# A change to a kernel

A Trainium2 kernel in Tile for eight cores. Each change is traced through the code before it is run; then its result is given, and at the end why.

## The inputs

From the reference program:

~~~python
kernel_name = 'mk_seq_postln_d1_jaxref_r4_a90ee1'
~~~

The reference program's inputs, by name, type and shape, before any split over the cores:

~~~text
L0_attn_x: bfloat16 [1, 4096, 512]
L0_attn_Wq: bfloat16 [2048, 512]
L0_attn_Wk: bfloat16 [512, 512]
L0_attn_Wv: bfloat16 [512, 512]
L0_attn_Wo: bfloat16 [512, 2048]
L0_ffn_SU_ug: bfloat16 [512]
L0_ffn_SU_dp: bfloat16 [2048]
L0_ffn_Wscale_ug: bfloat16 [4096]
L0_ffn_Wscale_dp: bfloat16 [512]
L0_ffn_W_up: bfloat16 [2048, 512]
L0_ffn_W_gate: bfloat16 [2048, 512]
L0_ffn_W_down: bfloat16 [512, 2048]
~~~

## The kernel

This version passes the check below.

~~~python
import numpy as np
import ml_dtypes
import concourse.bass as bass
import concourse.tile as tile
from concourse import mybir
BF = mybir.dt.bfloat16
F32 = mybir.dt.float32
ALU = mybir.AluOpType
ACT = mybir.ActivationFunctionType
ALL = ("core_a", "core_b", "hbm")
GROUP = [list(range(8))]
def input_shard_spec():
    return {
        "L0_attn_x": (None, ALL, None),
        "L0_attn_Wq": (ALL, None),
        "L0_attn_Wo": (None, ALL),
        "L0_ffn_Wscale_dp": (ALL,),
        "L0_ffn_W_up": (ALL, None),
        "L0_ffn_W_gate": (ALL, None),
        "L0_ffn_W_down": (ALL, None),
    }
def _hadamard(n):
    h = np.array([[1.0]])
    while h.shape[0] < n:
        h = np.block([[h, h], [h, -h]])
    return h
def _tables():
    bf = ml_dtypes.bfloat16
    ident = np.eye(128)
    h128 = _hadamard(128)
    t4 = np.kron(np.eye(32), _hadamard(4))
    t16 = np.kron(np.eye(8), _hadamard(16))
    kk = np.arange(128)
    mask = np.tile((kk[:, None] <= kk[None, :]).astype(np.float64), (1, 4))
    consts = np.concatenate([ident, h128, t4, t16, mask], axis=1).astype(bf)
    inv = 1.0 / 10000.0 ** (np.arange(0, 128, 2, dtype=np.float32) / 128)
    ang = np.arange(4096, dtype=np.float32)[:, None] * inv.astype(np.float32)
    cos = np.concatenate([np.cos(ang), np.cos(ang)], 1).T
    sin = np.concatenate([-np.sin(ang), np.sin(ang)], 1).T
    rope = np.stack([cos, sin], 1).reshape(128, 2, 8, 512).transpose(2, 0, 1, 3)
    rope = np.ascontiguousarray(rope).astype(bf)
    pre = np.zeros((8, 128, 7, 128))
    for r in range(8):
        for s in range(r):
            pre[r, :, s, :] = np.eye(128)
    return consts, rope, pre.astype(bf)
def kernel(tc, ins, outs):
    nc = tc.nc
    out = outs[0]
    consts_np, rope_np, pre_np = _tables()
    d_const = nc.inline_tensor(consts_np, "k_consts")
    d_rope = nc.inline_tensor(rope_np, "k_rope")
    d_pre = nc.inline_tensor(pre_np, "k_pre")
    pid = nc.sync.partition_id()
    x = ins["L0_attn_x"]
    EPS = 1e-6
    LN_EPS = 1e-5
    PE = mybir.EngineType.PE
    def after(inst, *deps, sync=True):
        cls = mybir.DependencyClass.Sync if sync else mybir.DependencyClass.NoSync
        for d in deps:
            tc.add_manual_dep(
                inst.ins, d.ins.name, mybir.DependencyInfo(cls, mybir.DependencyReason.DATA), reason="order"
            )
    from contextlib import ExitStack
    with ExitStack() as st:
        P = st.enter_context(tc.sbuf_pool(name="per", bufs=1))
        W2 = st.enter_context(tc.sbuf_pool(name="tmp", bufs=2))
        A3 = st.enter_context(tc.sbuf_pool(name="att", bufs=3))
        PS = st.enter_context(tc.psum_pool(name="ps", bufs=4))
        PS2 = st.enter_context(tc.psum_pool(name="ps2", bufs=2))
        def ptile(shape, dt, name):
            return P.tile(shape, dt, name=name)
        ident_t = ptile([128, 128], BF, "ident")
        consts = ptile([128, 896], BF, "consts")
        rope = ptile([128, 2, 512], BF, "rope")
        preI = ptile([128, 7, 128], BF, "preI")
        x_nat = ptile([128, 4, 512], BF, "x_nat")
        xT = ptile([128, 4, 512], BF, "xT")
        kfT = ptile([128, 4, 512], BF, "kfT")
        va = ptile([128, 4, 4, 130], BF, "va")
        Sj = ptile([128, 4, 4, 130], BF, "Sj")
        s_tot = ptile([128, 520], BF, "s_tot")
        kf = ptile([128, 4, 4, 128], BF, "kf")
        x1 = kf[:].rearrange("p a b c -> p a (b c)")
        x1T = xT
        neghalf = ptile([128, 1], F32, "neghalf")
        WQ = ptile([128, 8, 1024], BF, "WQ")
        WO = ptile([128, 8, 1024], BF, "WO")
        WUG = ptile([128, 8, 2048], BF, "WUG")
        WD = ptile([128, 8, 1024], BF, "WD")
        S_all = ptile([128, 8, 520], BF, "S_all")
        kvw = ptile([128, 16, 512], BF, "kvw")
        Yv = [WQ[:, :, 0:512], WQ[:, :, 512:1024], kvw[:, 0:8, :], kvw[:, 8:16, :]]
        nat52 = ptile([64, 128], BF, "nat52")
        fsc = ptile([128, 52], F32, "fsc")
        fcg = ptile([128, 16], F32, "fcg")
        fcu = ptile([128, 16], F32, "fcu")
        fsu = ptile([128, 4], F32, "fsu")
        q_cm = ExitStack()
        N = q_cm.enter_context(tc.sbuf_pool(name="nat", bufs=1))
        QT = q_cm.enter_context(tc.sbuf_pool(name="qtmp", bufs=4))
        wk_nat, wv_nat, wkT, wvT = (kvw[:, 4 * i : 4 * i + 4, :] for i in range(4))
        wq_nat = N.tile([128, 2, 512], BF, name="wq_nat")
        shq = N.tile([128, 1024], BF, name="shq")
        wo_nat = N.tile([128, 4, 256], BF, name="wo_nat")
        wu_nat = N.tile([128, 8, 128], BF, name="wu_nat")
        wg_nat = N.tile([128, 8, 128], BF, name="wg_nat")
        wd_nat = wq_nat[:].rearrange("p a (b c) -> p (a b) c", b=4)
        sho = shq
        shug = N.tile([128, 2048], BF, name="shug")
        shd = wo_nat[:].rearrange("p a b -> p (a b)")
        v_wd = N.tile([128, 64], BF, name="v_wd")
        cc = st.enter_context(
            tc.collective(
                replica_groups=GROUP,
                shared_outs=[t[:] for t in (WQ, WO, WUG, WD, S_all, kvw)],
                sems=9,
            )
        )
        sems = list(cc.sems)
        def gather(dst, src, sem, dep=()):
            inc = cc.remote_dma_broadcast_einops(dst, src, remote_sem=sem, repeat="R p f -> S p R f")
            for d in dep:
                after(cc.last_trigger, d)
            cc.wait_inc(sem, inc, acquire=[dst])
            return cc.last_trigger
        wsc = ins["L0_ffn_Wscale_ug"]
        def bcast(ap, n):
            return ap.rearrange("(o n) -> o n", o=1).broadcast_to([128, n])
        def flat_p(ap):
            return ap.rearrange("(c p) -> c p", p=128)
        nc.sync.dma_start(out=ident_t[:], in_=d_const[:, 0:128])
        nc.scalar.dma_start(out=wq_nat[:], in_=ins["L0_attn_Wq"].rearrange("(j p) f -> p j f", p=128))
        nc.sync.dma_start(out=x_nat[:], in_=x[0].rearrange("(j p) f -> p j f", p=128))
        nc.scalar.dma_start(out=wk_nat, in_=ins["L0_attn_Wk"].rearrange("(j p) f -> p j f", p=128))
        nc.sync.dma_start(out=rope[:], in_=d_rope[bass.ds(pid, 1)].rearrange("o p t f -> (o p) t f"))
        def load_wv():
            return nc.sync.dma_start(out=wv_nat, in_=ins["L0_attn_Wv"].rearrange("(j p) f -> p j f", p=128))
        def load_fold(t, n):
            flat = ins[n].rearrange("a (c p) -> (a c) p", p=128)
            nc.sync.dma_start(out=t, in_=flat.rearrange("(g q) p -> q g p", q=128))
        def load_late(i):
            if i == 0:
                nc.sync.dma_start(out=wo_nat[:], in_=ins["L0_attn_Wo"].rearrange("(j p) f -> p j f", p=128))
            elif i == 1:
                nc.sync.dma_start(out=consts[:], in_=d_const[:, 128:1024])
                nc.sync.dma_start(out=nat52[0:32, :], in_=flat_p(wsc[:]))
                nc.sync.dma_start(out=nat52[32:48, :], in_=flat_p(ins["L0_ffn_SU_dp"][:]))
                nc.sync.dma_start(out=nat52[48:52, :], in_=flat_p(ins["L0_ffn_SU_ug"][:]))
            elif i == 2:
                nc.sync.dma_start(out=preI[:], in_=d_pre[bass.ds(pid, 1)].rearrange("o p s e -> (o p) s e"))
                nc.sync.dma_start(out=v_wd[:], in_=bcast(ins["L0_ffn_Wscale_dp"][:], 64))
            elif i == 3:
                load_fold(wu_nat[:], "L0_ffn_W_up")
            elif i == 4:
                load_fold(wg_nat[:], "L0_ffn_W_gate")
            elif i == 5:
                load_fold(wd_nat, "L0_ffn_W_down")
        ident = ident_t[:]
        h128 = consts[:, 0:128]
        t4 = consts[:, 128:256]
        t16 = consts[:, 256:384]
        mask = consts[:, 384:896]
        cos = rope[:, 0, :]
        sin = rope[:, 1, :]
        nc.gpsimd.memset(va[:, :, :, 128:130], 1.0)
        nc.gpsimd.memset(neghalf[:], -0.5)
        def mm():
            return PS.tile([128, 512], F32, name="mm")
        def transpose_to(dst, blocks, eng):
            pt = PS.tile([128, 1024], BF, name="mm")
            for i, b in enumerate(blocks):
                nc.tensor.transpose(pt[:, i * 128 : (i + 1) * 128], b, ident)
            src = pt[:, : 128 * len(blocks)]
            return nc.vector.tensor_copy(dst, src) if eng == "v" else nc.scalar.copy(dst, src)
        st.enter_context(tc.manual_schedule(engines={PE, mybir.EngineType.SP}))
        for half in range(2):
            transpose_to(
                shq[:].rearrange("p (k r) -> p k r", k=4)[:, 2 * half : 2 * half + 2, :],
                [wq_nat[:, j, k * 128 : (k + 1) * 128] for k in (2 * half, 2 * half + 1) for j in range(2)],
                "sv"[half],
            )
        wq_sent = gather(WQ[:], shq[:], sems[0])
        def to_t(src, dst):
            r = []
            for half in range(2):
                ks = (2 * half, 2 * half + 1)
                r.append(
                    transpose_to(
                        dst[:, 2 * half : 2 * half + 2, :],
                        [src[:, j, k * 128 : (k + 1) * 128] for k in ks for j in range(4)],
                        "sv"[half],
                    )
                )
            return r
        to_t(x_nat, xT)
        after(load_wv(), wq_sent)
        to_t(wk_nat, wkT)
        late_i = [0]
        def feature_map(raw, dst, pool_cos):
            t1 = QT.tile([128, 2, 512], BF, name="t1")
            rot = QT.tile([128, 2, 512], BF, name="rot")
            cb = cos.unsqueeze(1).broadcast_to([128, 2, 512])
            sb = sin.unsqueeze(1).broadcast_to([128, 2, 512])
            nc.sync.dma_start(out=rot[0:64], in_=raw[64:128])
            swap = nc.sync.dma_start(out=rot[64:128], in_=raw[0:64])
            load_late(late_i[0])
            late_i[0] += 1
            (nc.gpsimd if pool_cos else nc.vector).tensor_tensor(t1[:], raw[:], cb, ALU.mult)
            nc.vector.tensor_tensor(rot[:], rot[:], sb, ALU.mult)
            nc.vector.tensor_tensor(t1[:], t1[:], rot[:], ALU.add)
            nc.scalar.activation(rot[:], t1[:], ACT.Exp)
            nc.gpsimd.tensor_scalar(raw[:], t1[:], 1.0, 1.0, ALU.mult, ALU.add)
            nc.vector.tensor_scalar(rot[:], rot[:], 1.0, None, ALU.min)
            nc.vector.tensor_tensor(dst, rot[:], raw[:], ALU.max)
            return swap
        for g in range(2):
            raw = QT.tile([128, 2, 512], BF, name="raw")
            for i in range(2):
                kv = 2 * g + i
                ps = mm()
                for k in range(4):
                    nc.tensor.matmul(
                        ps[:], wkT[:, k, kv * 128 : (kv + 1) * 128], xT[:, k, :], start=(k == 0), stop=(k == 3)
                    )
                nc.scalar.copy(raw[:, i, :], ps[:])
            feature_map(raw, kfT[:, 2 * g : 2 * g + 2, :], g == 1)
        def q_group(g, dst):
            raw = QT.tile([128, 2, 512], BF, name="raw")
            for i in range(2):
                h = 2 * g + i
                ps = mm()
                wq = WQ[:, h // 2, :].rearrange("p (k r) -> p k r", k=4)
                for k in range(4):
                    nc.tensor.matmul(
                        ps[:],
                        wq[:, k, (h % 2) * 128 : (h % 2 + 1) * 128],
                        xT[:, k, :],
                        start=(k == 0),
                        stop=(k == 3),
                    )
                nc.scalar.copy(raw[:, i, :], ps[:])
            return feature_map(raw, dst, g % 2 == 0 and g < 6)
        qf = ptile([128, 16, 512], BF, "qf")
        def qg(g):
            return q_group(g, qf[:, 2 * g : 2 * g + 2, :])
        def fold_a(w_nat, tm, half):
            p1 = mm()
            for g in range(4):
                nc.tensor.matmul(p1[:, g * 128 : (g + 1) * 128], w_nat[:, half * 4 + g, :], tm, start=True, stop=True)
            m = W2.tile([128, 512], BF, name="foldm")
            nc.scalar.copy(m[:], p1[:])
            return m
        def fold_b(m, evac, half):
            p2 = mm()
            nc.tensor.matmul(p2[:], h128, m[:], start=True, stop=True)
            evac(half, p2)
        def evac_ug(which):
            def f(half, p2):
                o = shug[:].rearrange("p (w c r) -> p w c r", w=2, c=4)[:, which, :, half * 128 : (half + 1) * 128]
                nc.scalar.copy(o, p2[:].rearrange("p (r c) -> p c r", c=4))
            return f
        def evac_d(half, p2):
            o = shd.rearrange("p (c o) -> p c o", c=16)[:, :, half * 32 : (half + 1) * 32]
            s = v_wd[:, half * 32 : (half + 1) * 32].unsqueeze(1).broadcast_to([128, 16, 32])
            nc.vector.tensor_tensor(o, p2[:].rearrange("p (o c) -> p c o", c=16), s, ALU.mult)
        folds = [(wu_nat, t4, evac_ug(0), h) for h in range(2)]
        folds += [(wg_nat, t4, evac_ug(1), h) for h in range(2)]
        folds += [(wd_nat, t16, evac_d, h) for h in range(2)]
        prev = []
        def fold(n):
            for _ in range(n):
                cur = None
                if folds:
                    w, tm, ev, h = folds.pop(0)
                    cur = (fold_a(w, tm, h), ev, h)
                if prev:
                    fold_b(*prev.pop())
                if cur is not None:
                    prev.append(cur)
        def transp_kf(jj):
            transpose_to(
                kf[:, 2 * jj : 2 * jj + 2, :, :].rearrange("p a b c -> p (a b c)"),
                [kfT[:, kv, j * 128 : (j + 1) * 128] for j in (2 * jj, 2 * jj + 1) for kv in range(4)],
                "sv"[jj],
            )
        stp = PS2.tile([128, 2, 512], F32, name="num")
        def local_state(j):
            for kv in range(4):
                nc.tensor.matmul(
                    stp[:, kv // 2, (kv % 2) * 256 : (kv % 2) * 256 + 130],
                    kf[:, j, kv, :],
                    va[:, j, kv, :],
                    start=(j == 0 and kv % 2 == 0),
                    stop=True,
                    skip_group_check=True,
                )
            sv = stp[:].rearrange("p b (t w) -> p (b t) w", w=256)[:, :, 0:130]
            if j < 3:
                nc.scalar.copy(Sj[:, j + 1], sv)
            else:
                nc.vector.tensor_copy(s_tot[:].rearrange("p (a b) -> p a b", a=4), sv)
        def v_proj():
            to_t(wv_nat, wvT)
            for j in range(4):
                ps = mm()
                for k in range(4):
                    nc.tensor.matmul(ps[:], xT[:, k, j * 128 : (j + 1) * 128], wvT[:, k, :], start=(k == 0), stop=(k == 3))
                nc.scalar.copy(va[:, j, :, 0:128], ps[:].rearrange("p (a b) -> p a b", a=4))
        qg(0)
        qg(1)
        v_proj()
        transpose_to(
            sho[:].rearrange("p (c o) -> p c o", c=2),
            [wo_nat[:, j, c * 128 : (c + 1) * 128] for c in range(2) for j in range(4)],
            "s",
        )
        qg(2)
        transp_kf(0)
        transp_kf(1)
        local_state(0)
        local_state(1)
        sw = qg(3)
        local_state(2)
        local_state(3)
        gather(S_all[:], s_tot[:], sems[1])
        wo_inc = 0
        def send_wo(i, dep):
            q = slice(i * 256, (i + 1) * 256)
            inc = cc.remote_dma_broadcast_einops(
                WO[:, :, q], sho[:, q], remote_sem=sems[2], repeat="R p f -> S p R f"
            )
            after(cc.last_trigger, dep)
            return inc
        wo_inc += send_wo(0, sw)
        pt = PS.tile([128, 1024], BF, name="mm")
        nc.tensor.transpose(pt[:, 0:52], nat52[0:52, :], ident[0:52, 0:52])
        nc.vector.tensor_copy(fsc[:], pt[:, 0:52])
        nc.gpsimd.tensor_scalar(fcg[:], fsc[:, 16:32], 0.5, 1.0, ALU.mult, ALU.mult)
        nc.gpsimd.tensor_tensor(fcu[:], fsc[:, 0:16], fsc[:, 16:32], ALU.mult)
        nc.gpsimd.tensor_tensor(fcu[:], fcu[:], fsc[:, 32:48], ALU.mult)
        nc.gpsimd.tensor_scalar(fcu[:], fcu[:], float(0.5 / np.sqrt(2048.0)), 1.0, ALU.mult, ALU.mult)
        nc.gpsimd.tensor_scalar(fsu[:], fsc[:, 48:52], float(1.0 / np.sqrt(512.0)), 1.0, ALU.mult, ALU.mult)
        wo_inc += send_wo(1, qg(4))
        wo_inc += send_wo(2, qg(5))
        sw = qg(6)
        pp = PS2.tile([128, 2, 512], F32, name="num")
        for b in range(2):
            for r in range(7):
                nc.tensor.matmul(
                    pp[:, b, 0:260], preI[:, r, :], S_all[:, r, b * 260 : (b + 1) * 260], start=(r == 0), stop=(r == 6)
                )
        ppv = pp[:, :, 0:260]
        sv = [Sj[:, j].rearrange("p (b a) w -> p b (a w)", b=2) for j in range(4)]
        nc.scalar.copy(sv[0], ppv)
        for j in range(1, 4):
            nc.vector.tensor_tensor(sv[j], ppv, sv[j], ALU.add)
        q_last = qg(7)
        wo_inc += send_wo(3, q_last)
        cc.wait_inc(sems[2], wo_inc, acquire=[WO[:]])
        def layernorm(ps, res, dst):
            s = W2.tile([128, 512], F32, name="ln_s")
            nc.vector.tensor_tensor(s[:], ps[:], res, ALU.add)
            bs = W2.tile([128, 6], F32, name="ln_bs")
            nc.vector.bn_stats(bs[:], s[:])
            mv = W2.tile([128, 2], F32, name="ln_mv")
            nc.vector.bn_aggr(mv[:], bs[:])
            rs = W2.tile([128, 1], F32, name="ln_rs")
            nc.vector.tensor_scalar(rs[:], mv[:, 1:2], LN_EPS, None, ALU.add)
            rs2 = W2.tile([128, 1], F32, name="ln_rs2")
            nc.gpsimd.tensor_tensor(rs2[:], rs[:], neghalf[:], ALU.pow)
            nc.vector.tensor_scalar(dst, s[:], mv[:, 0:1], rs2[:], ALU.subtract, ALU.mult)
        st_sc, st_num, st_nT, st_po = {}, {}, {}, {}
        def tsl(j):
            return slice(j * 128, (j + 1) * 128)
        def step_s(u):
            j, kv = divmod(u, 4)
            ps = mm()
            nc.tensor.matmul(ps[:], kfT[:, kv, tsl(j)], qf[:, 4 * kv : 4 * kv + 4, tsl(j)], start=True, stop=True)
            sc = A3.tile([128, 4, 128], BF, name="sc")
            nc.vector.tensor_tensor(sc[:].rearrange("p a b -> p (a b)"), ps[:], mask, ALU.mult)
            st_sc[u] = sc
        def step_n(u):
            j, kv = divmod(u, 4)
            sc = st_sc.pop(u)
            num = PS2.tile([128, 2, 512], F32, name="num")
            for i in range(4):
                o = num[:, i // 2, (i % 2) * 256 : (i % 2) * 256 + 129]
                nc.tensor.matmul(
                    o, qf[:, 4 * kv + i, tsl(j)], Sj[:, j, kv, 0:129], start=True, stop=False, skip_group_check=True
                )
                nc.tensor.matmul(o, sc[:, i, :], va[:, j, kv, 0:129], start=False, stop=True, skip_group_check=True)
            nv = num[:].rearrange("p b (t w) -> p (b t) w", w=256)
            rd = A3.tile([128, 4, 1], F32, name="rd")
            nc.vector.tensor_scalar(rd[:], nv[:, :, 128:129], EPS, None, ALU.add)
            rd2 = A3.tile([128, 4, 1], F32, name="rd2")
            nc.vector.reciprocal(rd2[:], rd[:])
            nm = A3.tile([128, 4, 128], BF, name="nm")
            if kv % 2:
                nc.vector.tensor_tensor(nm[:], nv[:, :, 0:128], rd2[:].broadcast_to([128, 4, 128]), ALU.mult)
            else:
                for i in range(4):
                    nc.scalar.activation(nm[:, i, :], nv[:, i, 0:128], ACT.Copy, scale=rd2[:, i, :])
            st_num[u] = nm
        def step_t(u):
            nm = st_num.pop(u)
            nT = A3.tile([128, 4, 128], BF, name="nT")
            transpose_to(nT[:].rearrange("p a b -> p (a b)"), [nm[:, i, :] for i in range(4)], "s")
            st_nT[u] = nT
        def step_w(u):
            j, kv = divmod(u, 4)
            nT = st_nT.pop(u)
            if kv == 0:
                st_po[j] = mm()
            po = st_po[j]
            for i in range(4):
                h = 4 * kv + i
                nc.tensor.matmul(
                    po[:],
                    nT[:, i, :],
                    WO[:, h // 2, (h % 2) * 512 : (h % 2 + 1) * 512],
                    start=(h == 0),
                    stop=(h == 15),
                )
            if kv == 3:
                layernorm(po, x_nat[:, j, :], x1[:, j, :])
        def step_x(j):
            pt = PS.tile([128, 8, 128], BF, name="mm")
            for k in range(4):
                nc.tensor.transpose(pt[:, k, 0:128], x1[:, j, k * 128 : (k + 1) * 128], ident)
            nc.vector.tensor_tensor(
                x1T[:, :, tsl(j)], pt[:, 0:4, :], fsu[:].unsqueeze(2).broadcast_to([128, 4, 128]), ALU.mult
            )
        for u in range(16 + 3):
            if u < 16:
                step_s(u)
            if 0 <= u - 1 < 16:
                step_n(u - 1)
            if 0 <= u - 2 < 16:
                step_t(u - 2)
            if 0 <= u - 3 < 16:
                step_w(u - 3)
            if 1 <= u <= 7:
                fold(1)
                if u == 5:
                    gather(WUG[:], shug[:], sems[3], dep=[q_last])
                elif u == 7:
                    gather(WD[:], shd, sems[4])
            if u >= 8 and (u - 8) % 4 == 0:
                step_x((u - 8) // 4)
        q_cm.close()
        F2 = st.enter_context(tc.sbuf_pool(name="ffn2", bufs=2, reuse_waits="tile"))
        hT = qf
        def gate_up(half, R):
            hs = slice(half * 256, (half + 1) * 256)
            wr = WUG[:, R, :].rearrange("p (w c r) -> p w c r", w=2, c=4)
            if R % 2:
                gu = [mm()[:].rearrange("p (b t) -> p b t", b=2) for _ in range(2)]
            else:
                gp = PS2.tile([128, 2, 2, 256], F32, name="num")
                gu = [gp[:, 0], gp[:, 1]]
            for which in (1, 0):
                for b in range(2):
                    for k in range(4):
                        nc.tensor.matmul(
                            gu[1 - which][:, b, :],
                            wr[:, which, k, b * 128 : (b + 1) * 128],
                            x1T[:, k, hs],
                            start=(k == 0),
                            stop=(k == 3),
                            skip_group_check=True,
                        )
            th = F2.tile([128, 2, 256], F32, name="th")
            for b in range(2):
                nc.scalar.activation(
                    th[:, b, :], gu[0][:, b, :], ACT.Tanh, scale=fcg[:, 2 * R + b : 2 * R + b + 1]
                )
            sg = F2.tile([128, 2, 256], BF, name="sg")
            nc.vector.scalar_tensor_tensor(sg[:], th[:], 1.0, gu[0], ALU.add, ALU.mult)
            for b in range(2):
                nc.vector.scalar_tensor_tensor(
                    hT[:, 2 * R + b, hs],
                    gu[1][:, b, :],
                    fcu[:, 2 * R + b : 2 * R + b + 1],
                    sg[:, b, :],
                    ALU.mult,
                    ALU.mult,
                )
        def down(j):
            pd = mm()
            for c in range(16):
                nc.tensor.matmul(
                    pd[:], hT[:, c, tsl(j)], WD[:, :, c * 64 : (c + 1) * 64], start=(c == 0), stop=(c == 15)
                )
            y = F2.tile([128, 512], BF, name="y")
            layernorm(pd, x1[:, j, :], y[:])
            inc = cc.remote_dma_broadcast_einops(Yv[j], y[:], remote_sem=sems[5 + j], repeat="R p f -> S p R f")
            cc.wait_inc(sems[5 + j], inc, acquire=[Yv[j]])
            ov = out[0].rearrange("(r j p) f -> j r p f", r=8, j=4)[j]
            nc.sync.dma_start(out=ov.rearrange("r p f -> p r f"), in_=Yv[j])
        for R in range(8):
            gate_up(0, R)
            if R == 1:
                step_x(3)
        gate_up(1, 0)
        gate_up(1, 1)
        down(0)
        down(1)
        for R in range(2, 8):
            gate_up(1, R)
        down(2)
        down(3)
~~~

## The check

Each version is built for the chip and then run in the instruction-level simulator with its race detector on. The run must end, and the outputs must be finite and agree with the reference within bounds. A version can fail by a data race, a semaphore race, a deadlock, NaN or inf, wrong values, a read of memory that it has not written, or a refusal by the build. The simulator fills memory that was never written with NaN and refuses most reads of bytes that still belong to an earlier tile. Tile gives a tile its slot at its first write; tiles of one tag take their slots in the order in which the code first writes them, while other ready work may be reordered; a deadlock over slots is found when the kernel is built. The race detector takes semaphore waits and drains, with what follows from them, as order. Queue order serves between TensorE's matmuls and transposes, except in the row-tile case below; on another engine it does not order a compute instruction's write after an earlier compute instruction's read, whatever the distance. It also counts as data races, when nothing orders them, two engines on one PSUM bank and 32-partition quadrant, reads included; two matmuls from different row tiles of one tiling mode into one bank and quadrant; and two Pool instructions in which different Q7 cores both read or both write the same 16 partitions, the cores being counted from each operand's start partition. A wait on an engine's compute instruction covers its earlier compute instructions. Most reads of SBUF or PSUM bytes last written under another tensor's name are refused, padding included.

## Change 1, to the kernel above

~~~diff
--- before.py
+++ after.py
@@ -55,7 +55,8 @@
     x = ins["L0_attn_x"]
     EPS = 1e-6
     LN_EPS = 1e-5
-    PE = mybir.EngineType.PE
+    ET = mybir.EngineType
+    ALL_ENG = {ET.PE, ET.SP, ET.Activation, ET.DVE, ET.Pool}
     def after(inst, *deps, sync=True):
         cls = mybir.DependencyClass.Sync if sync else mybir.DependencyClass.NoSync
         for d in deps:
@@ -97,7 +98,7 @@
         fcg = ptile([128, 16], F32, "fcg")
         fcu = ptile([128, 16], F32, "fcu")
         fsu = ptile([128, 4], F32, "fsu")
-        q_cm = ExitStack()
+        q_cm = st.enter_context(ExitStack())
         N = q_cm.enter_context(tc.sbuf_pool(name="nat", bufs=1))
         QT = q_cm.enter_context(tc.sbuf_pool(name="qtmp", bufs=4))
         wk_nat, wv_nat, wkT, wvT = (kvw[:, 4 * i : 4 * i + 4, :] for i in range(4))
@@ -174,7 +175,7 @@
                 nc.tensor.transpose(pt[:, i * 128 : (i + 1) * 128], b, ident)
             src = pt[:, : 128 * len(blocks)]
             return nc.vector.tensor_copy(dst, src) if eng == "v" else nc.scalar.copy(dst, src)
-        st.enter_context(tc.manual_schedule(engines={PE, mybir.EngineType.SP}))
+        st.enter_context(tc.manual_schedule(engines=ALL_ENG))
         for half in range(2):
             transpose_to(
                 shq[:].rearrange("p (k r) -> p k r", k=4)[:, 2 * half : 2 * half + 2, :],
@@ -197,54 +198,45 @@
         to_t(x_nat, xT)
         after(load_wv(), wq_sent)
         to_t(wk_nat, wkT)
+        qf = ptile([128, 16, 512], BF, "qf")
+        cb = cos.unsqueeze(1).broadcast_to([128, 2, 512])
+        sb = sin.unsqueeze(1).broadcast_to([128, 2, 512])
         late_i = [0]
-        def feature_map(raw, dst, pool_cos):
+        feat = []
+        def stage_a(hook=None):
+            g = len(feat)
+            raw = QT.tile([128, 2, 512], BF, name="raw")
+            for i in range(2):
+                ps = mm()
+                for k in range(4):
+                    if g < 2:
+                        w = wkT[:, k, (2 * g + i) * 128 : (2 * g + i + 1) * 128]
+                    else:
+                        w = WQ[:, g - 2, :].rearrange("p (k r) -> p k r", k=4)[:, k, i * 128 : (i + 1) * 128]
+                    nc.tensor.matmul(ps[:], w, xT[:, k, :], start=(k == 0), stop=(k == 3))
+                nc.scalar.copy(raw[:, i, :], ps[:])
+                if hook is not None:
+                    hook(i)
             t1 = QT.tile([128, 2, 512], BF, name="t1")
             rot = QT.tile([128, 2, 512], BF, name="rot")
-            cb = cos.unsqueeze(1).broadcast_to([128, 2, 512])
-            sb = sin.unsqueeze(1).broadcast_to([128, 2, 512])
             nc.sync.dma_start(out=rot[0:64], in_=raw[64:128])
             swap = nc.sync.dma_start(out=rot[64:128], in_=raw[0:64])
             load_late(late_i[0])
             late_i[0] += 1
-            (nc.gpsimd if pool_cos else nc.vector).tensor_tensor(t1[:], raw[:], cb, ALU.mult)
+            (nc.gpsimd if g in (1, 2, 4, 6) else nc.vector).tensor_tensor(t1[:], raw[:], cb, ALU.mult)
+            feat.append((raw, t1, rot))
+            return swap
+        def stage_b(g):
+            raw, t1, rot = feat[g]
             nc.vector.tensor_tensor(rot[:], rot[:], sb, ALU.mult)
             nc.vector.tensor_tensor(t1[:], t1[:], rot[:], ALU.add)
             nc.scalar.activation(rot[:], t1[:], ACT.Exp)
             nc.gpsimd.tensor_scalar(raw[:], t1[:], 1.0, 1.0, ALU.mult, ALU.add)
+        def stage_c(g):
+            raw, t1, rot = feat[g]
+            dst = kfT[:, 2 * g : 2 * g + 2, :] if g < 2 else qf[:, 2 * g - 4 : 2 * g - 2, :]
             nc.vector.tensor_scalar(rot[:], rot[:], 1.0, None, ALU.min)
             nc.vector.tensor_tensor(dst, rot[:], raw[:], ALU.max)
-            return swap
-        for g in range(2):
-            raw = QT.tile([128, 2, 512], BF, name="raw")
-            for i in range(2):
-                kv = 2 * g + i
-                ps = mm()
-                for k in range(4):
-                    nc.tensor.matmul(
-                        ps[:], wkT[:, k, kv * 128 : (kv + 1) * 128], xT[:, k, :], start=(k == 0), stop=(k == 3)
-                    )
-                nc.scalar.copy(raw[:, i, :], ps[:])
-            feature_map(raw, kfT[:, 2 * g : 2 * g + 2, :], g == 1)
-        def q_group(g, dst):
-            raw = QT.tile([128, 2, 512], BF, name="raw")
-            for i in range(2):
-                h = 2 * g + i
-                ps = mm()
-                wq = WQ[:, h // 2, :].rearrange("p (k r) -> p k r", k=4)
-                for k in range(4):
-                    nc.tensor.matmul(
-                        ps[:],
-                        wq[:, k, (h % 2) * 128 : (h % 2 + 1) * 128],
-                        xT[:, k, :],
-                        start=(k == 0),
-                        stop=(k == 3),
-                    )
-                nc.scalar.copy(raw[:, i, :], ps[:])
-            return feature_map(raw, dst, g % 2 == 0 and g < 6)
-        qf = ptile([128, 16, 512], BF, "qf")
-        def qg(g):
-            return q_group(g, qf[:, 2 * g : 2 * g + 2, :])
         def fold_a(w_nat, tm, half):
             p1 = mm()
             for g in range(4):
@@ -308,32 +300,38 @@
                 for k in range(4):
                     nc.tensor.matmul(ps[:], xT[:, k, j * 128 : (j + 1) * 128], wvT[:, k, :], start=(k == 0), stop=(k == 3))
                 nc.scalar.copy(va[:, j, :, 0:128], ps[:].rearrange("p (a b) -> p a b", a=4))
-        qg(0)
-        qg(1)
+        wo_inc = [0]
+        def send_wo(i):
+            q = slice(i * 256, (i + 1) * 256)
+            wo_inc[0] += cc.remote_dma_broadcast_einops(
+                WO[:, :, q], sho[:, q], remote_sem=sems[2], repeat="R p f -> S p R f"
+            )
+        stage_a()
+        stage_a()
+        stage_b(0)
+        stage_a()
+        stage_b(1)
+        stage_c(0)
         v_proj()
+        stage_b(2)
+        stage_c(1)
+        stage_a()
+        transp_kf(0)
+        transp_kf(1)
+        stage_b(3)
+        stage_c(2)
+        stage_a(hook=lambda i: local_state(i))
         transpose_to(
             sho[:].rearrange("p (c o) -> p c o", c=2),
             [wo_nat[:, j, c * 128 : (c + 1) * 128] for c in range(2) for j in range(4)],
             "s",
         )
-        qg(2)
-        transp_kf(0)
-        transp_kf(1)
-        local_state(0)
-        local_state(1)
-        sw = qg(3)
-        local_state(2)
-        local_state(3)
+        stage_b(4)
+        stage_c(3)
+        stage_a(hook=lambda i: local_state(2 + i))
         gather(S_all[:], s_tot[:], sems[1])
-        wo_inc = 0
-        def send_wo(i, dep):
-            q = slice(i * 256, (i + 1) * 256)
-            inc = cc.remote_dma_broadcast_einops(
-                WO[:, :, q], sho[:, q], remote_sem=sems[2], repeat="R p f -> S p R f"
-            )
-            after(cc.last_trigger, dep)
-            return inc
-        wo_inc += send_wo(0, sw)
+        stage_b(5)
+        stage_c(4)
         pt = PS.tile([128, 1024], BF, name="mm")
         nc.tensor.transpose(pt[:, 0:52], nat52[0:52, :], ident[0:52, 0:52])
         nc.vector.tensor_copy(fsc[:], pt[:, 0:52])
@@ -342,9 +340,15 @@
         nc.gpsimd.tensor_tensor(fcu[:], fcu[:], fsc[:, 32:48], ALU.mult)
         nc.gpsimd.tensor_scalar(fcu[:], fcu[:], float(0.5 / np.sqrt(2048.0)), 1.0, ALU.mult, ALU.mult)
         nc.gpsimd.tensor_scalar(fsu[:], fsc[:, 48:52], float(1.0 / np.sqrt(512.0)), 1.0, ALU.mult, ALU.mult)
-        wo_inc += send_wo(1, qg(4))
-        wo_inc += send_wo(2, qg(5))
-        sw = qg(6)
+        stage_a()
+        stage_b(6)
+        stage_c(5)
+        send_wo(0)
+        stage_a()
+        stage_b(7)
+        stage_c(6)
+        send_wo(1)
+        stage_a()
         pp = PS2.tile([128, 2, 512], F32, name="num")
         for b in range(2):
             for r in range(7):
@@ -353,12 +357,14 @@
                 )
         ppv = pp[:, :, 0:260]
         sv = [Sj[:, j].rearrange("p (b a) w -> p b (a w)", b=2) for j in range(4)]
+        stage_b(8)
+        stage_c(7)
+        send_wo(2)
+        q_last = stage_a()
         nc.scalar.copy(sv[0], ppv)
+        stage_c(8)
         for j in range(1, 4):
             nc.vector.tensor_tensor(sv[j], ppv, sv[j], ALU.add)
-        q_last = qg(7)
-        wo_inc += send_wo(3, q_last)
-        cc.wait_inc(sems[2], wo_inc, acquire=[WO[:]])
         def layernorm(ps, res, dst):
             s = W2.tile([128, 512], F32, name="ln_s")
             nc.vector.tensor_tensor(s[:], ps[:], res, ALU.add)
@@ -370,7 +376,9 @@
             nc.vector.tensor_scalar(rs[:], mv[:, 1:2], LN_EPS, None, ALU.add)
             rs2 = W2.tile([128, 1], F32, name="ln_rs2")
             nc.gpsimd.tensor_tensor(rs2[:], rs[:], neghalf[:], ALU.pow)
-            nc.vector.tensor_scalar(dst, s[:], mv[:, 0:1], rs2[:], ALU.subtract, ALU.mult)
+            def finish():
+                nc.vector.tensor_scalar(dst, s[:], mv[:, 0:1], rs2[:], ALU.subtract, ALU.mult)
+            return finish
         st_sc, st_num, st_nT, st_po = {}, {}, {}, {}
         def tsl(j):
             return slice(j * 128, (j + 1) * 128)
@@ -424,7 +432,8 @@
                     stop=(h == 15),
                 )
             if kv == 3:
-                layernorm(po, x_nat[:, j, :], x1[:, j, :])
+                return layernorm(po, x_nat[:, j, :], x1[:, j, :])
+            return None
         def step_x(j):
             pt = PS.tile([128, 8, 128], BF, name="mm")
             for k in range(4):
@@ -432,25 +441,7 @@
             nc.vector.tensor_tensor(
                 x1T[:, :, tsl(j)], pt[:, 0:4, :], fsu[:].unsqueeze(2).broadcast_to([128, 4, 128]), ALU.mult
             )
-        for u in range(16 + 3):
-            if u < 16:
-                step_s(u)
-            if 0 <= u - 1 < 16:
-                step_n(u - 1)
-            if 0 <= u - 2 < 16:
-                step_t(u - 2)
-            if 0 <= u - 3 < 16:
-                step_w(u - 3)
-            if 1 <= u <= 7:
-                fold(1)
-                if u == 5:
-                    gather(WUG[:], shug[:], sems[3], dep=[q_last])
-                elif u == 7:
-                    gather(WD[:], shd, sems[4])
-            if u >= 8 and (u - 8) % 4 == 0:
-                step_x((u - 8) // 4)
-        q_cm.close()
-        F2 = st.enter_context(tc.sbuf_pool(name="ffn2", bufs=2, reuse_waits="tile"))
+        F2 = st.enter_context(tc.sbuf_pool(name="ffn2", bufs=2))
         hT = qf
         def gate_up(half, R):
             hs = slice(half * 256, (half + 1) * 256)
@@ -494,20 +485,57 @@
                     pd[:], hT[:, c, tsl(j)], WD[:, :, c * 64 : (c + 1) * 64], start=(c == 0), stop=(c == 15)
                 )
             y = F2.tile([128, 512], BF, name="y")
-            layernorm(pd, x1[:, j, :], y[:])
-            inc = cc.remote_dma_broadcast_einops(Yv[j], y[:], remote_sem=sems[5 + j], repeat="R p f -> S p R f")
-            cc.wait_inc(sems[5 + j], inc, acquire=[Yv[j]])
-            ov = out[0].rearrange("(r j p) f -> j r p f", r=8, j=4)[j]
-            nc.sync.dma_start(out=ov.rearrange("r p f -> p r f"), in_=Yv[j])
-        for R in range(8):
+            ln = layernorm(pd, x1[:, j, :], y[:])
+            def fin():
+                ln()
+                inc = cc.remote_dma_broadcast_einops(Yv[j], y[:], remote_sem=sems[5 + j], repeat="R p f -> S p R f")
+                cc.wait_inc(sems[5 + j], inc, acquire=[Yv[j]])
+                ov = out[0].rearrange("(r j p) f -> j r p f", r=8, j=4)[j]
+                nc.sync.dma_start(out=ov.rearrange("r p f -> p r f"), in_=Yv[j])
+            return fin
+        ln_fin = None
+        for u in range(16 + 3):
+            if u < 16:
+                step_s(u)
+            if u == 0:
+                stage_b(9)
+                send_wo(3)
+                cc.wait_inc(sems[2], wo_inc[0], acquire=[WO[:]])
+            if 0 <= u - 1 < 16:
+                step_n(u - 1)
+            if u == 0:
+                stage_c(9)
+            if ln_fin is not None:
+                ln_fin()
+                ln_fin = None
+            if 0 <= u - 2 < 16:
+                step_t(u - 2)
+            if 0 <= u - 3 < 16:
+                ln_fin = step_w(u - 3)
+            if 1 <= u <= 7:
+                fold(1)
+                if u == 5:
+                    gather(WUG[:], shug[:], sems[3])
+                elif u == 7:
+                    gather(WD[:], shd, sems[4])
+            if u >= 8 and (u - 8) % 4 == 0:
+                step_x((u - 8) // 4)
+            if u >= 16:
+                gate_up(0, u - 16)
+        ln_fin()
+        gate_up(0, 3)
+        step_x(3)
+        for R in range(4, 8):
             gate_up(0, R)
-            if R == 1:
-                step_x(3)
         gate_up(1, 0)
         gate_up(1, 1)
-        down(0)
-        down(1)
-        for R in range(2, 8):
+        fin = down(0)
+        gate_up(1, 2)
+        fin()
+        fin = down(1)
+        gate_up(1, 3)
+        fin()
+        for R in range(4, 8):
             gate_up(1, R)
-        down(2)
-        down(3)
+        down(2)()
+        down(3)()
~~~

### Trace

1. Hunks in order.
- `ALL_ENG` replaces `PE`, and `manual_schedule` now covers PE, SP, Activation, DVE and Pool.
- `q_cm = st.enter_context(ExitStack())` replaces the free-standing stack. It holds pools `nat` and `qtmp`.
- `feature_map`/`q_group` become `stage_a/b/c` over the list `feat` (tags `raw`, `t1`, `rot`, 4 slots each). `qf` moves up.
- `local_state` moves into hooks of `stage_a`. `send_wo` loses its `after` edges, and `wo_inc` becomes a list.
- The pp work, `stage_b(9)`, `stage_c(9)` and the `sems[2]` wait move.
- `layernorm` returns `finish`, and `down` returns `fin`.
- `q_cm.close()` is removed, and `ffn2` loses `reuse_waits="tile"`.
- `gate_up(0, 0..2)` moves into the u loop. Gate-ups are set between `down` and `fin`.

2. Indices of the stages. Calls to `stage_a` run 0, 1, 2, 3, 4 (hook), 5 (hook), 6, 7, 8, 9. `g < 2` uses wkT heads 0..3. g=2 uses `WQ[:, 0]` and g=9 uses `WQ[:, 7]`. The old head h=2g'+i used `WQ[:, h // 2]` = `WQ[:, g']`, with g' = g-2, so the weights agree. dst for g=9 is `qf[:, 14:16]`. `stage_b` and `stage_c` each cover 0..9 once. Values match.

3. Do four slots of `raw`, `t1`, `rot` deadlock on in-order engines? `stage_a` 4 takes the slots of group 0, whose last access is `stage_c(0)`, traced before `v_proj`. `stage_a` 5 needs c1, 6 needs c2, 7 needs c3, 8 needs c4, and 9 needs c5. Each is traced earlier: c5 precedes a7, and c4 precedes a6. No slot waits on a later instruction.

4. Late loads. `load_late` runs at a0..a5. `wo_nat` (a0) is transposed after a4. `consts` (a1) and `nat52` (a1) are read after a5. `preI` (a2) is read after a8. `wd_nat` (a5) overlays `wq_nat`, whose transposes come first of all. Every reader is after its writer under the same tile name.

5. Local state. `transp_kf` follows c0 and c1, which write kfT. `va` is complete after `v_proj`. a4 runs `local_state(0)` and `(1)`, and a5 runs `(2)` and `(3)`. `s_tot` is written in j=3, and the gather follows. The accumulation in `stp` keeps the order j=0..3, with `start` only at j=0, kv 0 and 2, the first matmul of each bank. The `has_written` rule for groups sharing a bank, as the Trainium skill's PSUM page states it, is respected. The matmuls in between write `mm` banks.

6. PSUM. `mm` takes 4 × 1 bank and `num` takes 2 × 2 banks, 8 banks in all. `stp` is read out at a5. `pp` is read by the copy and the three adds before the u loop. `step_n(0)` and `step_n(1)` then take those slots after earlier-traced readers. `st_po[3]` lives from u=15 to u=18. At u=17 `gate_up(0,1)` needs two `mm` tiles beside it. The pt of `step_t(15)` is emptied by an ACT copy traced before. Three free slots suffice.

7. Does moving c9 into u=0 leave `qf` unread-before-write? `step_s(0)` reads heads 0..3, from c2 and c3. u=1 reads 4..7 (c4, c5), u=2 reads 8..11 (c6, c7), and u=3 reads 12..15 (c8, c9). c9 is traced at u=0, so it precedes its first reader.

8. Deferred layernorm. `step_w(3)` runs at u=6 and stores `ln_fin`. At u=7 it is called before the next assignment. `step_x(0)` is at u=8. For j=1 the trips are 10, 11, 12, and for j=2 they are 14, 15, 16. For j=3, u=18 stores it, and `ln_fin()` after the loop precedes `step_x(3)`. `ln_s`, `ln_mv` and `ln_rs2` have two slots with one pending use. Closed.

9. `gate_up(0, R)` from u=16 reads `x1T[:, k, 0:256]`, tokens of `step_x(0)` and `(1)`, done at u=8 and 12. It writes `hT` columns 0..255, while `step_n(15)` at u=16 reads `qf` columns 384..511. These are disjoint, and `half=1` comes after the whole attention loop.

10. Folds and sends. `fold` at u=1..7 finishes `shug` at u=5 (b3) and `shd` at u=7 (b5), each ahead of its gather. The removed `after` edges pointed at swap DMAs, which touch `rot`, not `sho`, `shug`, `WO` or `WUG`. They carried no data. `send_wo` 0..3 sum into `wo_inc[0]` before the single `wait_inc`, and `step_w(0)` at u=3 is behind it. The engine that carries a `wait_inc` is not printed. Every core sends all four quarters before waiting in traced order, so no circular wait shows.

11. SBUF space. Formerly `q_cm.close()` ended `nat` and `qtmp` before `ffn2` opened. Now `q_cm` sits in `st`, below `ffn2`, so it unwinds after it and all pools live together. Bytes per partition, with small tiles padded to 32:
- per: ident 256, consts 1792, rope 2048, preI 1792, x_nat, xT, kfT and kf 4 × 4096 = 16384, va and Sj 2 × 4160 = 8320, s_tot 1056, neghalf 32, WQ, WO and WD 3 × 16384 = 49152, WUG 32768, S_all 8320, kvw 16384, nat52 256, fsc 224, fcg and fcu 128, fsu 32, qf 16384. Sum 155328.
- nat: wq_nat, shq, wo_nat, wu_nat, wg_nat 5 × 2048 = 10240, shug 4096, v_wd 128. Sum 14464.
- qtmp: 3 tags × 4 × 2048 = 24576.
- tmp: 2 × (1024 + 2048 + 4 × 32) = 6400.
- att: 3 × (3 × 1024 + 2 × 32) = 9408.
- ffn2: 2 × (2048 + 1024 + 1024) = 8192.

12. The old peak is 155328 + 14464 + 24576 + 6400 + 9408 = 210176, with `ffn2` inside the freed 39040. The new total is 218368. The Trainium skill's SBUF page gives 224 KiB per partition, of which about 208 KiB is usable after 16 KiB of DMA-descriptor scratch, which is 212992. The old peak fits with 2816 to spare; the new one exceeds it by 5376. Could padding be the difference? Without it the total drops by about 300 bytes, still over by more than 5000. Could `ffn2` share space another way? Nothing printed closes a pool before it opens. A build that does not reserve the scratch, leaving 229376, would accept it.

13. Weighing. The order of stages, slots, banks and reads closes everywhere it was followed. The one fault is the space total. It does not depend on any schedule and is met while the build places the pools, before any instruction runs. The remaining doubt is whether the full 16 KiB is withheld. The forecast is a refusal for lack of SBUF, set off by dropping `q_cm.close()` before `F2`.

Verdict before the run: the build refuses it (chance of passing: 30 in 100).

### Result

The version was refused by the build.

~~~text
ValueError: Not enough space for pool "ffn2" with 8 kb per partition, max_allocated=0 in MemoryType.SB. There was 2.59375 kb per partition left
Pool allocated at kernel.py:444
~~~

## Trying a fix

Steps 11 and 12 found it: with `q_cm` left open, `ffn2` needs 8 kb and 2.59375 kb remain, so 5.40625 kb are missing. A repair can free that much; one slot fewer in `qtmp` frees three tags of 2 kb and keeps the new lifetimes.

~~~diff
--- before.py
+++ after.py
@@ -101,5 +101,5 @@
         q_cm = st.enter_context(ExitStack())
         N = q_cm.enter_context(tc.sbuf_pool(name="nat", bufs=1))
-        QT = q_cm.enter_context(tc.sbuf_pool(name="qtmp", bufs=4))
+        QT = q_cm.enter_context(tc.sbuf_pool(name="qtmp", bufs=3))
         wk_nat, wv_nat, wkT, wvT = (kvw[:, 4 * i : 4 * i + 4, :] for i in range(4))
         wq_nat = N.tile([128, 2, 512], BF, name="wq_nat")
~~~

The space left becomes 8.59375 kb against 8 kb, a margin of 608 bytes. With three slots `stage_a` 3 needs `stage_c(0)`, and so on up to `stage_a` 9, which needs `stage_c(6)`; each of these is traced earlier, so no slot deadlock follows. The risk is a race that the refusal hid, chiefly around the removed edges before the sends. By step 10 those edges carried no data, so passing is likelier than not. Chance of passing: 77 in 100.

The patched version passed the check.

The run confirms that 8.59375 kb are enough for `ffn2` and that three slots per `qtmp` tag neither deadlock nor race under the check; it was not made on a chip. The patch cures the fault. It gives up one slot each of `raw`, `t1` and `rot`, so group g waits for `stage_c(g - 3)` instead of `stage_c(g - 4)`. The removed `after` edges passed only together with the rest.

## Why change 1 failed

Pools that are open together must fit together: the message reports that `ffn2` did not fit in what the other open pools left, and the limit of about 208 KiB usable per partition comes from the Trainium skill's SBUF page. Before the change, `q_cm.close()` returned 14464 + 24576 = 39040 bytes before `ffn2` opened, so the three pools were never open at once.

On a chip. The build refuses this version, so no program exists and nothing reaches a chip.

The trace in hindsight. The forecast was right, and by the true cause: steps 11 and 12 decided it. Step 12 has two wrong figures. "with 2816 to spare": the message reports 2656 bytes left with the same pools open. "exceeds it by 5376": the excess is 8192 − 2656 = 5536. The pool sums recount as written; the printed tiles do not account for the other 160 bytes.

The result settles the doubt in steps 12 and 13 whether the scratch is withheld: had it not been, about 16 KiB more would have been free and the 8 kb would have fitted.

Step 10 left one point open, "The engine that carries a `wait_inc` is not printed": by default no engine carries it, since it executes nothing; it holds this core's later accesses to `WO`. The refused version never ran, so it tested none of the ordering in steps 3 to 10; the patched version ran with that order, but with three slots where step 3 counts four.

To carry over. When a change removes the close of a pool before another pool opens, add up in bytes everything then open and compare it with the roughly 208 KiB usable per partition. Where it does not fit, a pool with several large tags frees one slot of each tag that takes its `bufs` when that drops by one; first check that every slot's last access is still traced before its next writer.
